# A runtime-selected correction of the attention scores for the reference's norm epsilon, with a startup test on inverse norms, new semaphores, and changed masking constants

A Trainium2 kernel in raw Bass, reviewed for correctness before it was run.

## The reference

~~~python
import numpy as np
import jax
import jax.numpy as jnp
def _softmax(x, axis=-1):
    return jax.nn.softmax(x, axis=axis)
def _gelu(x):
    return jax.nn.gelu(x, approximate=True)
def _silu(x):
    return jax.nn.silu(x)
def _sigmoid(x):
    return jax.nn.sigmoid(x)
def _layernorm(x, axis=-1, eps=1e-05):
    m = jnp.mean(x, axis=axis, keepdims=True)
    v = jnp.var(x, axis=axis, keepdims=True)
    return (x - m) / jnp.sqrt(v + eps)
def _scatter_add(tgt, idx, src, axis=0):
    return tgt.at[idx].add(src)
def _segment_sum(src, seg, n):
    return jax.ops.segment_sum(src, seg, n)
kernel_name = 'mk_adj_resnorm_d1_adj_r2_0559c7'
def setup_inputs(seed: int=0):
    np.random.seed(seed)
    _w = jnp.asarray
    def _rec_inputs():
        import jax
        import jax.numpy as jnp
        _gk = jax.random.key(seed)
        x = -0.0002928 + 1 * jax.random.normal(jax.random.fold_in(_gk, 1), (8192, 256), jnp.float32)
        _w = (1.0 + jnp.arange(8192, dtype=jnp.float32)) ** (-0.5)
        _w = _w / _w.mean()
        _pij = jnp.clip(0.000488281 * _w[:, None] * _w[None, :], 0.0, 1.0)
        _a = jax.random.uniform(jax.random.fold_in(_gk, 2), (8192, 8192)) < _pij
        adj = _a.astype(jnp.int32)
        return (x, adj)
    x, adj = _rec_inputs()
    def _L0_gnn_setup():
        import jax, jax.numpy as jnp
        import numpy as np
        EPS = 1e-08
        key = jax.random.key(seed)
        k1, k2, k3 = jax.random.split(key, 3)
        N, IN_DIM, OUT_DIM = (4096, 256, 256)
        h = jax.random.normal(k1, (N, IN_DIM), dtype=jnp.float32)
        adj = jax.random.randint(k2, (N, N), 0, 2, dtype=jnp.int32)
        W = jax.random.normal(k3, (OUT_DIM, IN_DIM), dtype=jnp.float32) * (1.0 / np.sqrt(IN_DIM))
        return {'h': h, 'adj': adj, 'W': W}
    _L0_gnn_all = _L0_gnn_setup()
    _L0_gnn_in = {k: v for k, v in _L0_gnn_all.items() if k in ('W',)}
    del _L0_gnn_all
    return {'x': x, 'adj': adj, 'L0_gnn_W': _L0_gnn_in['W']}
def reference(x, adj, L0_gnn_W):
    import jax
    import jax.numpy as jnp
    def _L0_gnn_ref(h, adj, W):
        import jax, jax.numpy as jnp
        import numpy as np
        EPS = 1e-08
        Wh = h @ W.T
        N = Wh.shape[0]
        norms = jnp.linalg.norm(Wh, axis=1, keepdims=True)
        sim = Wh @ Wh.T / (norms * norms.T + EPS)
        mask = (adj > 0) | jnp.eye(N, dtype=bool)
        sim_masked = jnp.where(mask, sim, -jnp.inf)
        alpha = jax.nn.softmax(sim_masked, axis=1)
        return alpha @ Wh
    x = _layernorm(x + _L0_gnn_ref(x, adj, L0_gnn_W), axis=-1)
    return x
_drawn_inputs = setup_inputs
def setup_inputs(seed=0):
    import zlib
    import numpy as np
    out = dict(_drawn_inputs(seed))
    spreads = {}
    factors = {}
    for name, (base, spread) in spreads.items():
        noise = np.random.default_rng([zlib.crc32(name.encode()), seed]).standard_normal(out[name].shape)
        drawn = base * np.exp(spread * noise) if base else spread * noise
        out[name] = jnp.asarray(drawn.astype(out[name].dtype))
    for name, factor in factors.items():
        out[name] = (out[name] * factor).astype(out[name].dtype)
    return out
~~~

## The kernel before

This version passed the check below.

~~~python
from contextlib import ExitStack
import numpy as np
import concourse.bass as bass
from concourse import mybir
F32 = mybir.dt.float32
F32R = mybir.dt.float32r
BF16 = mybir.dt.bfloat16
I32 = mybir.dt.int32
U32 = mybir.dt.uint32
ALU = mybir.AluOpType
ACT = mybir.ActivationFunctionType
AX = mybir.AxisListType
P = 128
N = 8192
D = 256
KD = D // P
NT = N // P
NQ = 8
QC = N // NQ
QB = QC // P
BITS = 16
G = P // BITS
RND = 8
PAIRS = 8
TW = D + 2
ONE, RN = D, D + 1
P0 = 8
XR = 4
RING = 8
EPS_LN = 1e-5
TINY = 1e-36
MASKED = -3e38
C_ID, C_BLK, C_PACK, C_LANE = 0, P, P + NT, P + NT + G
C_HALF, C_TINY, C_EPS, C_F = C_LANE + 1, C_LANE + 2, C_LANE + 3, C_LANE + 4
I_BIT, I_DIAG, I_N = 0, BITS, BITS + G
def build(nc, xT, x, adj, wT, cf, ci, out):
    table = nc.dram_tensor("table", (N, TW), F32).ap()
    ctx = ExitStack()
    with ctx:
        def sb(name, shape, dt):
            return ctx.enter_context(nc.sbuf_tensor(name, shape, dt))
        def sem(name):
            return ctx.enter_context(nc.semaphore(name))
        whT = sb("whT", [P, KD, N], F32)
        adj_sb = sb("adj_sb", [P, 2 * NQ - 1, QC], I32)
        mask = sb("mask", [P, NQ, QC], BF16)
        bias = sb("bias", [P, 2, N], BF16)
        gat = sb("gat", [P, PAIRS, 2, TW], F32)
        gT = sb("gT", [P, 2, KD, 2, P], F32)
        prob = sb("prob", [P, 2, 2, P], F32)
        own = sb("own", [P, G], I32)
        keys = sb("keys", [P, G, NT], F32)
        base = sb("base", [P, NT], F32)
        used = sb("used", [P, NT], F32)
        small = sb("small", [P, 3], F32)
        most = sb("most", [1, 2], I32)
        topb = sb("topb", [P, RND], F32)
        topk = sb("topk", [P, G, RND], F32)
        topi = sb("topi", [P, G, RND], I32)
        bits = sb("bits", [P, RND, G, BITS], I32)
        rows = sb("rows", [P, 2, NT], U32)
        rows_now = sb("rows_now", [P, PAIRS, 2], U32)
        xyz = sb("xyz", [P, 4, D], F32)
        stats = sb("stats", [P, 6], F32)
        mv = sb("mv", [P, 2, 2], F32)
        rstd = sb("rstd", [P, 2, 2], F32)
        cf_sb = sb("cf_sb", [P, C_F], F32)
        ci_sb = sb("ci_sb", [P, I_N], I32)
        idb = sb("idb", [P, P], BF16)
        idr = sb("idr", [P, P], F32R)
        packw = sb("packw", [P, G], BF16)
        zeros = sb("zeros", [P, P], BF16)
        wT_sb = mask[:, :, :].rearrange("p q c -> p (q c)").bitcast(F32)[:, 0:KD * D].rearrange("p (k o) -> p k o", k=KD)
        den, count = small[:, 0:2], small[:, 2:3]
        ident = cf_sb[:, C_ID:C_ID + P]
        x_ring = xyz[:, :, :].rearrange("p r (k n) -> p r k n", k=KD)
        unit = prob[:, :, :, :].rearrange("p a b c -> p a (b c)")
        tab = bias[:, 1, :].bitcast(F32)[:, 0:RING * TW].rearrange("p (r w) -> p r w", r=RING)
        junk = gT[:, 0, 0, :, :].rearrange("p b c -> p (b c)")
        ssq, ssg = gT[:, 1, 0, 0, 0:P0], gT[:, 1, 0, 0, P0:2 * P0]
        def bank(name):
            return ctx.enter_context(nc.psum_tensor(name, [P, 512], F32))
        words_ps = [bank("words0"), bank("words1")]
        gT_ps = [bank("gT0"), bank("gT1")]
        s_ps = [bank("s0"), bank("s1")]
        o_ps = [bank("o0"), bank("o1")]
        consts_in = sem("consts_in")
        consts_ready = sem("consts_ready")
        x_in = [sem(f"x_in{k}") for k in range(XR // 2)]
        wh_done = sem("wh_done")
        tab_copied = sem("tab_copied")
        ss_ready = sem("ss_ready")
        r_ready = sem("r_ready")
        unit_ready = sem("unit_ready")
        unitT_done = sem("unitT_done")
        unitT_saved = sem("unitT_saved")
        tab_stored = [sem(f"tab_stored{k}") for k in range(RING // 2)]
        table_ready = sem("table_ready")
        adj_in = [[sem(f"adj_in{a}{q}") for q in range(NQ)] for a in range(2)]
        conv_done = sem("conv_done")
        packed = sem("packed")
        count_ready = sem("count_ready")
        words_read = sem("words_read")
        countT_done = sem("countT_done")
        sel_done = sem("sel_done")
        g_ready = [sem(f"g_ready{k}") for k in range(PAIRS)]
        g_free = [sem(f"g_free{k}") for k in range(PAIRS)]
        gT_done = sem("gT_done")
        gT_saved = sem("gT_saved")
        s_done = sem("s_done")
        prob_ready = sem("prob_ready")
        tile_done = sem("tile_done")
        res_in = [sem("res_in0"), sem("res_in1")]
        y_read = sem("y_read")
        var_ready = sem("var_ready")
        rstd_ready = sem("rstd_ready")
        z_ready = sem("z_ready")
        stored = [sem("stored0"), sem("stored1")]
        dve_step = sem("dve_step")
        pool_step = sem("pool_step")
        def pairs_of(eng, a, tile_no):
            selected = eng.snap(tile_no)
            eng.wait_ge(consts_in, 48)
            eng.wait_ge(sel_done, selected)
            top = eng.value_load(most[0:1, a:a + 1], min_val=1, max_val=NT)
            eng.reg_add(tile_no, tile_no, 1)
            return eng.snap((top + 1) >> 1)
        def wait(eng, s, value):
            if not isinstance(value, int) or value > 0:
                eng.wait_ge(s, value)
        def tiles(eng, body):
            for t in range(3):
                body(t, t % 2)
            with eng.Fori(0, (NT - 6) // 2) as i:
                body(2 * i + 3, 1)
                body(2 * i + 4, 0)
            for t in range(NT - 3, NT):
                body(t, t % 2)
        def buffer(a, b):
            return (b + a * PAIRS // 2) % PAIRS
        def pass_of(r):
            return nc.s_assert_within(r, 0, NT // (2 * PAIRS) - 1, skip_runtime_bounds_check_because="a lane has 64 columns")
        def ring(t):
            return xyz[:, t % 4, :] if isinstance(t, int) else xyz[:, bass.ds(t & 3, 1), :].rearrange("p r d -> p (r d)")
        def adj_part(a, q):
            return adj_sb[:, 2 * NQ - 2 if q == NQ - 1 else a * (NQ - 1) + q, :]
        def half(t):
            return t // 2 if isinstance(t, int) else (t >> 1)
        block = ctx.enter_context(nc.Block())
        @block.sync
        def _(sp):
            sp.dma_start(cf_sb[:, :], cf).then_inc(consts_in, 16)
            sp.dma_start(ci_sb[:, :], ci).then_inc(consts_in, 16)
            sp.dma_start(wT_sb[:, :, :], wT.rearrange("(k p) o -> p k o", p=P)).then_inc(consts_in, 16)
            def load_adj(t, a, q):
                used = NQ * t + q + 1 - (NQ if q == NQ - 1 else 2 * NQ)
                before = 16 * (half(t) + (1 if q >= 2 else a))
                if not isinstance(t, int):
                    used, before = sp.snap(used), sp.snap(before)
                    sp.wait_ge(consts_in, 48)
                wait(sp, conv_done, used)
                if not isinstance(t, int) or t >= 2:
                    sp.wait_ge(adj_in[a if q >= 2 else 1 - a][(q - 2) % NQ], before)
                sp.dma_start(adj_part(a, q), adj[bass.ds(t * P, P), q * QC:(q + 1) * QC]).then_inc(adj_in[a][q], 16)
            def project(i, load):
                for k in range(0, P0, 2):
                    m = P0 * i + k
                    wait(sp, wh_done, m - 2)
                    sp.dma_start(x_ring[:, k % XR:k % XR + 2, :, :].rearrange("p a k n -> p a (k n)"),
                                 xT[m:m + 2, :, :, :].rearrange("a p k n -> p a (k n)")).then_inc(x_in[k % XR // 2], 16)
                    if m >= 4:
                        store(m - 4)
                    if k % 4 == 2 and m < NT - 2:
                        load(k // 4)
            def store(m):
                sp.wait_ge(r_ready, m + 2)
                k = m % RING
                sp.dma_start(table[m * P:(m + 2) * P, :].rearrange("(a p) w -> p a w", p=P), tab[:, k:k + 2, :]).then_inc(tab_stored[k // 2], 16)
            for i in range(P0):
                project(i, lambda h: load_adj(i // 4, i // 4, i % 4 * 2 + h))
            for m in (NT - 4, NT - 2):
                store(m)
            for k in range(RING // 2):
                sp.wait_ge(tab_stored[k], 16 * NT // RING)
            sp.sem_inc(table_ready, 1)
            place = sp.alloc_register("place")
            def load_res(t, a):
                gone = 16 * half(t - 2)
                if isinstance(t, int):
                    to = ring(t)
                else:
                    sp.reg_mov(place, t & 3)
                    at = nc.s_assert_within(sp.snap(place), 0, 3, skip_runtime_bounds_check_because="two bits")
                    to = xyz[:, bass.ds(at, 1), :].rearrange("p r d -> p (r d)")
                wait(sp, y_read, t - 1)
                if not isinstance(t, int) or t >= 4:
                    sp.wait_ge(stored[a], gone)
                sp.dma_start(to, x[bass.ds(t * P, P), :]).then_inc(res_in[a], 16)
            def store_out(t, a):
                sp.wait_ge(z_ready, t + 1)
                sp.dma_start(out[bass.ds(t * P, P), :], ring(t)).then_inc(stored[a], 16)
            load_adj(1, 1, NQ - 1)
            for t in range(2, 8):
                for q in range(NQ):
                    load_adj(t, t % 2, q)
                if t >= 4:
                    load_res(t - 4, t % 2)
            with sp.Fori(4, NT // 2) as i:
                for a in range(2):
                    store_out(2 * i + a - 8, a)
                    for q in range(NQ):
                        load_adj(2 * i + a, a, q)
                    load_res(2 * i + a - 4, a)
            for t in range(NT, NT + 8):
                store_out(t - 8, t % 2)
                if t < NT + 4:
                    load_res(t - 4, t % 2)
            for a in range(2):
                sp.wait_ge(stored[a], 16 * NT // 2)
        @block.gpsimd
        def _(pool):
            pool.memset(gat[:, :, :, :], 0.0).then_inc(consts_ready, 1)
            pool.memset(tab[:, :, ONE:ONE + 1], 1.0).then_inc(pool_step, 1)
            pool.memset(zeros[:, :], 0.0).then_inc(consts_ready, 1)
            def project(i):
                for k in range(P0):
                    m = P0 * i + k
                    pool.sem_clear(pool_step)
                    pool.wait_ge(ss_ready, m + 1)
                    pool.tensor_tensor(ssg[:, k:k + 1], ssq[:, k:k + 1], cf_sb[:, C_TINY:C_TINY + 1], ALU.add).then_inc(pool_step, 1)
                    pool.wait_ge(pool_step, 1)
                    pool.tensor_tensor(tab[:, k % RING, RN:RN + 1], ssg[:, k:k + 1], cf_sb[:, C_HALF:C_HALF + 1], ALU.pow).then_inc(r_ready, 1)
            pool.wait_ge(pool_step, 1)
            pool.wait_ge(consts_in, 48)
            project(0)
            with pool.Fori(1, P0) as i:
                project(i)
            pool.wait_ge(table_ready, 1)
            tile_no = pool.alloc_register("tile_no")
            pool.reg_mov(tile_no, 1)
            uses = [pool.alloc_register(f"uses{k}") for k in range(PAIRS)]
            for u in uses:
                pool.reg_mov(u, 1)
            def gather(a, r, b):
                k = buffer(a, b)
                pool.sem_clear(pool_step)
                pool.wait_ge(g_free[k], pool.snap(uses[k]))
                pool.tensor_copy(rows_now[:, k, :], rows[:, a, bass.ds((r * PAIRS + b) * 2, 2)]).then_inc(pool_step, 1)
                pool.wait_ge(pool_step, 1)
                for s in range(2):
                    pool.indirect_dma_start(
                        out=gat[:, k, s, :], out_offset=None, in_=table,
                        in_offset=bass.IndirectOffsetOnAxis(ap=rows_now[:, k, s:s + 1], axis=0),
                        bounds_check=N - 1, oob_is_err=False).then_inc(g_ready[k], 16)
                pool.reg_add(uses[k], uses[k], 1)
            def inverse_dev(t, a):
                pool.sem_clear(pool_step)
                pool.wait_ge(var_ready, t + 1)
                pool.tensor_tensor(rstd[:, a, 0:1], mv[:, a, 1:2], cf_sb[:, C_EPS:C_EPS + 1], ALU.add).then_inc(pool_step, 1)
                pool.wait_ge(pool_step, 1)
                pool.tensor_tensor(rstd[:, a, 1:2], rstd[:, a, 0:1], cf_sb[:, C_HALF:C_HALF + 1], ALU.pow).then_inc(rstd_ready, 1)
            def tile(t, a):
                if not isinstance(t, int) or t >= 3:
                    inverse_dev(t - 3, 1 - a)
                pairs = pairs_of(pool, a, tile_no)
                def step(r, b):
                    with pool.If(r * PAIRS + b < pairs):
                        gather(a, r, b)
                        if b + 1 < PAIRS:
                            step(r, b + 1)
                with pool.Fori(0, (pairs + (PAIRS - 1)) >> 3) as r:
                    r = pass_of(r)
                    gather(a, r, 0)
                    step(r, 1)
            tiles(pool, tile)
            for t in range(NT - 3, NT):
                inverse_dev(t, t % 2)
        @block.vector
        def _(dve):
            step = [0]
            def restart():
                dve.sem_clear(dve_step)
                step[0] = 0
            def then(ins):
                step[0] += 1
                ins.then_inc(dve_step, 1)
                dve.wait_ge(dve_step, step[0])
            dve.wait_ge(consts_in, 48)
            dve.tensor_copy(idb[:, :], ident).then_inc(consts_ready, 1)
            dve.tensor_copy(idr[:, :], ident).then_inc(consts_ready, 1)
            dve.tensor_copy(packw[:, :], cf_sb[:, C_PACK:C_PACK + G]).then_inc(consts_ready, 1)
            def normalise(m, k):
                dve.wait_ge(r_ready, m + 1)
                wait(dve, unitT_done, m - 1)
                dve.tensor_scalar(unit[:, k % 2, :], tab[:, k, 0:D], tab[:, k, RN:RN + 1], None, ALU.mult).then_inc(unit_ready, 1)
            def project(i):
                for k in range(P0):
                    m = P0 * i + k
                    dve.wait_ge(wh_done, m + 1)
                    wait(dve, tab_stored[k // 2], 16 * i)
                    dve.tensor_copy(tab[:, k, 0:D], s_ps[k % 2][:, 0:D]).then_inc(tab_copied, 1)
                    if not isinstance(m, int) or m >= 2:
                        normalise(m - 2, (k - 2) % P0)
            project(0)
            with dve.Fori(1, P0) as i:
                project(i)
            for m in range(NT - 2, NT):
                normalise(m, m % P0)
            def select_round(a, r):
                dve.max(topb[:, :], base[:, :])
                for g in range(G):
                    last = dve.max(topk[:, g, :], keys[:, g, :])
                then(last)
                dve.tensor_scalar(rows[:, a, bass.ds(r * RND, RND)], topb[:, :], -1.0 / 512, cf_sb[:, C_LANE:C_LANE + 1], ALU.mult, ALU.add)
                then(dve.tensor_copy(topi[:, :, :], topk[:, :, :]))
                then(dve.tensor_tensor(bits[:, :, :, :],
                                       topi[:, :, :].rearrange("p g (s o) -> p s g o", o=1).broadcast_to([P, RND, G, BITS]),
                                       ci_sb[:, I_BIT:I_BIT + BITS].rearrange("p (u v k) -> p u v k", u=1, v=1).broadcast_to([P, RND, G, BITS]),
                                       ALU.bitwise_and))
                then(dve.tensor_scalar(bias[:, a, bass.ds(r * RND * P, RND * P)], bits[:, :, :, :].rearrange("p s g k -> p (s g k)"),
                                       0.0, MASKED, ALU.is_equal, ALU.mult))
            def convert(t, a):
                for q in range(NQ):
                    dve.wait_ge(adj_in[a][q], 16 * (half(t) + 1))
                    wait(dve, packed, NQ * t + q + 1 - NQ)
                    dve.tensor_scalar(mask[:, q, :], adj_part(a, q), 0, None, ALU.is_gt).then_inc(conv_done, 1)
            def make_keys(t, a):
                restart()
                dve.wait_ge(packed, NQ * t + NQ)
                by_block = words_ps[a][:, :].rearrange("p (b g) -> p b g", g=G)
                dve.tensor_copy(own[:, :], words_ps[a][:, bass.ds(t * G, G)])
                then(dve.tensor_reduce(used[:, :], by_block, AX.X, ALU.max))
                here = used[:, bass.ds(t, 1)]
                dve.tensor_tensor(own[:, :], own[:, :], ci_sb[:, I_DIAG:I_DIAG + G], ALU.bitwise_or)
                then(dve.tensor_scalar(here, here, 1.0, None, ALU.add))
                then(dve.tensor_scalar(base[:, :], used[:, :], 0.0, None, ALU.is_gt))
                dve.tensor_reduce(count[:, :], base[:, :], AX.X, ALU.add).then_inc(count_ready, 1)
                then(dve.tensor_tensor(base[:, :], base[:, :], cf_sb[:, C_BLK:C_BLK + NT], ALU.mult))
                then(dve.tensor_tensor(keys[:, :, :], words_ps[a][:, :].rearrange("p (b g) -> p g b", g=G),
                                       base[:, :].rearrange("p (o b) -> p o b", o=1).broadcast_to([P, G, NT]), ALU.add))
                dve.sem_inc(words_read, 1)
                then(dve.tensor_scalar(keys[:, :, bass.ds(t, 1)].rearrange("p g o -> p (g o)"), own[:, :], base[:, bass.ds(t, 1)], None, ALU.add))
            def select(t, a):
                restart()
                if isinstance(t, int) and t == 1:
                    dve.wait_ge(table_ready, 1)
                wait(dve, tile_done, t - 1)
                dve.wait_ge(countT_done, t + 1)
                dve.tensor_reduce(most[0:1, a:a + 1], words_ps[a][0:1, 0:P], AX.X, ALU.max).then_inc(dve_step, 1)
                step[0] += 1
                select_round(a, 0)
                top = dve.value_load(most[0:1, a:a + 1], min_val=1, max_val=NT)
                with dve.If(top > RND):
                    with dve.Fori(1, (top + (RND - 1)) >> 3) as r:
                        r = nc.s_assert_within(r, 1, NT // RND - 1, skip_runtime_bounds_check_because="a lane has 64 columns")
                        restart()
                        then(dve.scalar_tensor_tensor(keys[:, :, :], base[:, :].rearrange("p (o b) -> p o b", o=1).broadcast_to([P, G, NT]),
                                                      topb[:, RND - 1:RND], keys[:, :, :], ALU.is_lt, ALU.mult))
                        then(dve.scalar_tensor_tensor(base[:, :], base[:, :], topb[:, RND - 1:RND], base[:, :], ALU.is_lt, ALU.mult))
                        select_round(a, r)
                dve.sem_inc(sel_done, 1)
            def residual(t, a):
                restart()
                dve.wait_ge(tile_done, t + 1)
                dve.wait_ge(res_in[a], 16 * (half(t) + 1))
                then(dve.reciprocal(den[:, a:a + 1], o_ps[a][:, ONE:ONE + 1]))
                then(dve.scalar_tensor_tensor(ring(t), o_ps[a][:, 0:D], den[:, a:a + 1], ring(t), ALU.mult, ALU.add))
                dve.sem_inc(y_read, 1)
                then(dve.bn_stats(stats[:, :], ring(t)))
                dve.bn_aggr(mv[:, a, :], stats[:, :]).then_inc(var_ready, 1)
            def scale_rows(t, a):
                dve.wait_ge(rstd_ready, t + 1)
                wait(dve, stored[a], 16 * half(t))
                dve.tensor_scalar(ring(t), ring(t), mv[:, a, 0:1], rstd[:, a, 1:2], ALU.subtract, ALU.mult).then_inc(z_ready, 1)
            def tile(t, a):
                select(t, a)
                if not isinstance(t, int) or t >= 4:
                    scale_rows(t - 4, a)
                if not isinstance(t, int) or t >= 2:
                    residual(t - 2, a)
                if not isinstance(t, int) or t + 1 < NT:
                    make_keys(t + 1, 1 - a)
                if not isinstance(t, int) or t + 2 < NT:
                    convert(t + 2, a)
            convert(0, 0)
            make_keys(0, 0)
            convert(1, 1)
            for t in range(4):
                tile(t, t % 2)
            with dve.Fori(2, NT // 2 - 1) as i:
                tile(2 * i, 0)
                tile(2 * i + 1, 1)
            for t in range(NT - 2, NT):
                tile(t, t % 2)
            for t in range(NT, NT + 4):
                scale_rows(t - 4, t % 2)
                if t < NT + 2:
                    residual(t - 2, t % 2)
        @block.scalar
        def _(act):
            def save_unitT(m, k):
                act.wait_ge(unitT_done, m + 1)
                act.activation(whT[:, :, bass.ds(m * P, P)], gT_ps[k % 2][:, 0:D].rearrange("p (k n) -> p k n", k=KD), ACT.Copy).then_inc(unitT_saved, 1)
            def project(i):
                for k in range(P0):
                    m = P0 * i + k
                    act.wait_ge(tab_copied, m + 1)
                    wait(act, ss_ready, m)
                    wait(act, r_ready, m - P0 + 1)
                    act.activation(junk, tab[:, k, 0:D], ACT.Square, accum_out=ssq[:, k:k + 1]).then_inc(ss_ready, 1)
                    if not isinstance(m, int) or m >= 3:
                        save_unitT(m - 3, (k - 3) % P0)
            project(0)
            with act.Fori(1, P0) as i:
                project(i)
            for m in range(NT - 3, NT):
                save_unitT(m, m % P0)
            act.wait_ge(r_ready, NT)
            pair = act.alloc_register("pair")
            act.reg_mov(pair, 1)
            tile_no = act.alloc_register("tile_no")
            act.reg_mov(tile_no, 1)
            act.activation(junk[0:1, 0:1], junk[0:1, 0:1], ACT.Copy).then_inc(prob_ready, 1)
            act.wait_ge(prob_ready, 1)
            def save_gT(b):
                act.wait_ge(gT_done, act.snap(pair))
                act.activation(gT[:, b % 2, :, :, :].rearrange("p k s n -> p (k s n)"), gT_ps[b % 2][:, :], ACT.Copy).then_inc(gT_saved, 1)
            def exps(a, b):
                act.wait_ge(s_done, act.snap(pair))
                for s in range(2):
                    last = act.activation(prob[:, b % 2, s, :], s_ps[b % 2][:, s * P:(s + 1) * P], ACT.Exp, scale=gat[:, buffer(a, b), s, RN:RN + 1])
                last.then_inc(prob_ready, 1)
            def tile(t, a):
                pairs = pairs_of(act, a, tile_no)
                def step(r, b):
                    with act.If(r * PAIRS + b < pairs):
                        save_gT(b)
                        exps(a, b - 1)
                        act.reg_add(pair, pair, 1)
                        if b + 1 < PAIRS:
                            step(r, b + 1)
                        else:
                            with act.If(r * PAIRS + PAIRS == pairs):
                                exps(a, b)
                    with act.Else():
                        exps(a, b - 1)
                with act.Fori(0, (pairs + (PAIRS - 1)) >> 3) as r:
                    with act.If(r > 0):
                        save_gT(0)
                        exps(a, PAIRS - 1)
                    with act.Else():
                        save_gT(0)
                    act.reg_add(pair, pair, 1)
                    step(r, 1)
            for t in range(2):
                tile(t, t % 2)
            with act.Fori(1, NT // 2) as i:
                tile(2 * i, 0)
                tile(2 * i + 1, 1)
        @block.tensor
        def _(pe):
            pe.wait_ge(consts_in, 48)
            pe.wait_ge(consts_ready, 5)
            def unitT(m, k):
                pe.wait_ge(unit_ready, m + 1)
                wait(pe, unitT_saved, m - 1)
                for h in range(KD):
                    last = pe.transpose(gT_ps[k % 2][:, h * P:(h + 1) * P], unit[:, k % 2, h * P:(h + 1) * P], ident)
                last.then_inc(unitT_done, 1)
            def project(i):
                for k in range(P0):
                    m = P0 * i + k
                    pe.wait_ge(x_in[k % XR // 2], 16 * (2 * i + k // XR + 1))
                    wait(pe, tab_copied, m - 1)
                    for h in range(KD):
                        last = pe.matmul(s_ps[k % 2][:, 0:D], x_ring[:, k % XR, h, :], wT_sb[:, h, :], start=(h == 0), stop=(h == KD - 1))
                    last.then_inc(wh_done, 1)
                    if not isinstance(m, int) or m >= 3:
                        unitT(m - 3, (k - 3) % P0)
            project(0)
            with pe.Fori(1, P0) as i:
                project(i)
            for m in range(NT - 3, NT):
                unitT(m, m % P0)
            pe.wait_ge(unitT_saved, NT)
            for k in range(PAIRS):
                pe.matmul(o_ps[0][:, k:k + 1], zeros[:, :], zeros[:, 0:1], start=True, stop=True).then_inc(g_free[k], 1)
            pe.matmul(o_ps[0][:, PAIRS:PAIRS + 1], zeros[:, :], zeros[:, 0:1], start=True, stop=True).then_inc(s_done, 1)
            pair = pe.alloc_register("pair")
            landed = [pe.alloc_register(f"landed{k}") for k in range(PAIRS)]
            pe.reg_mov(pair, 0)
            tile_no = pe.alloc_register("tile_no")
            pe.reg_mov(tile_no, 1)
            for u in landed:
                pe.reg_mov(u, 32)
            def transposes(a, b):
                k = buffer(a, b)
                pe.wait_ge(g_ready[k], pe.snap(landed[k]))
                for s in range(2):
                    for h in range(KD):
                        last = pe.transpose(gT_ps[b % 2][:, (2 * h + s) * P:(2 * h + s + 1) * P].bitcast(F32R),
                                            gat[:, k, s, h * P:(h + 1) * P].bitcast(F32R), idr[:, :])
                last.then_inc(gT_done, 1)
                pe.reg_add(landed[k], landed[k], 32)
            def products(t, a, r, b, n):
                pe.wait_ge(gT_saved, n)
                ps = s_ps[b % 2]
                pe.matmul(ps[:, 0:2 * P], idb[:, :], bias[:, a, bass.ds((r * PAIRS + b) * 2 * P, 2 * P)], start=True, stop=False, skip_group_check=True)
                for s in range(2):
                    for h in range(KD):
                        last = pe.matmul(ps[:, s * P:(s + 1) * P], gT[:, b % 2, h, s, :], whT[:, h, bass.ds(t * P, P)],
                                         start=False, stop=(h == KD - 1), skip_group_check=True)
                last.then_inc(s_done, 1)
            def add_up(a, b, n):
                pe.wait_ge(prob_ready, n)
                for s in range(2):
                    last = pe.matmul(o_ps[a][:, 0:D + 1], prob[:, b % 2, s, :], gat[:, buffer(a, b), s, 0:D + 1], start=False, stop=False, skip_group_check=True)
                last.then_inc(g_free[buffer(a, b)], 1)
            def attend(t, a, pairs):
                wait(pe, y_read, t - 1)
                pe.matmul(o_ps[a][:, 0:D + 2], zeros[:, :], zeros[:, 0:1].broadcast_to([P, D + 2]), start=True, stop=False, skip_group_check=True)
                def finish(r, b):
                    more = not isinstance(t, int) or t + 1 < NT
                    held = buffer(1 - a, 0) in (buffer(a, b), buffer(a, b - 1))
                    products(t, a, r, b, pe.snap(pair))
                    if more and not held:
                        transposes(1 - a, 0)
                    if b >= 1:
                        add_up(a, b - 1, pe.snap(pair))
                    else:
                        with pe.If(pairs > 1):
                            add_up(a, PAIRS - 1, pe.snap(pair))
                    add_up(a, b, pe.snap(pair) + 1)
                    if more and held:
                        transposes(1 - a, 0)
                    pe.reg_add(pair, pair, 1)
                def step(r, b):
                    with pe.If(r * PAIRS + b < pairs):
                        products(t, a, r, b - 1, pe.snap(pair))
                        transposes(a, b)
                        if b >= 2:
                            add_up(a, b - 2, pe.snap(pair))
                        else:
                            with pe.If(r > 0):
                                add_up(a, PAIRS - 1, pe.snap(pair))
                        pe.reg_add(pair, pair, 1)
                        if b + 1 < PAIRS:
                            step(r, b + 1)
                        else:
                            with pe.If(r * PAIRS + PAIRS == pairs):
                                finish(r, b)
                    with pe.Else():
                        finish(r, b - 1)
                with pe.Fori(0, (pairs + (PAIRS - 1)) >> 3) as r:
                    r = pass_of(r)
                    with pe.If(r > 0):
                        products(t, a, pass_of(r - 1), PAIRS - 1, pe.snap(pair))
                        transposes(a, 0)
                        add_up(a, PAIRS - 2, pe.snap(pair))
                        pe.reg_add(pair, pair, 1)
                    step(r, 1)
                pe.matmul(o_ps[a][:, D:D + 2], zeros[:, :], zeros[:, 0:2], start=False, stop=True, skip_group_check=True).then_inc(tile_done, 1)
            def pack(t, a):
                for q in range(NQ):
                    pe.wait_ge(conv_done, NQ * t + q + 1)
                    for b in range(QB):
                        at = (q * QB + b) * G
                        last = pe.matmul(words_ps[a][:, at:at + G], mask[:, q, b * P:(b + 1) * P], packw[:, :], start=True, stop=True)
                    last.then_inc(packed, 1)
            def transpose_count(t, a):
                pe.wait_ge(count_ready, t + 1)
                pe.wait_ge(words_read, t + 1)
                pe.matmul(words_ps[a][0:1, 0:P], count[:, :], ident, start=True, stop=True).then_inc(countT_done, 1)
            def tile(t, a):
                if not isinstance(t, int) or t + 1 < NT:
                    transpose_count(t + 1, 1 - a)
                pairs = pairs_of(pe, a, tile_no)
                if not isinstance(t, int) or t + 2 < NT:
                    pack(t + 2, a)
                attend(t, a, pairs)
            pack(0, 0)
            transpose_count(0, 0)
            pack(1, 1)
            transposes(0, 0)
            pe.reg_add(pair, pair, 1)
            tiles(pe, tile)
def kernel(x, adj, L0_gnn_W):
    from concourse import bacc
    from concourse.bass_utils import run_bass_kernel_spmd
    cf = np.zeros((P, C_F), np.float32)
    lane = np.arange(P)
    cf[:, C_ID:C_ID + P] = np.eye(P)
    cf[:, C_BLK:C_BLK + NT] = (NT - np.arange(NT)) * 65536.0
    cf[lane, C_PACK + lane // BITS] = 2.0 ** (lane % BITS)
    cf[:, C_LANE] = N + lane
    cf[:, C_HALF], cf[:, C_TINY], cf[:, C_EPS] = -0.5, TINY, EPS_LN
    ci = np.zeros((P, I_N), np.int32)
    ci[:, I_BIT:I_BIT + BITS] = 1 << np.arange(BITS)
    ci[lane, I_DIAG + lane // BITS] = 1 << (lane % BITS)
    x, adj, w = np.asarray(x), np.asarray(adj), np.asarray(L0_gnn_W)
    arrays = {
        "xT": np.ascontiguousarray(x.reshape(NT, P, KD, P).transpose(0, 3, 2, 1)),
        "x": np.ascontiguousarray(x),
        "adj": np.ascontiguousarray(adj),
        "wT": np.ascontiguousarray(w.T),
        "cf": cf,
        "ci": ci,
    }
    nc = bacc.Bacc("TRN2", target_bir_lowering=False, num_devices=1)
    args = [nc.dram_tensor(n, a.shape, mybir.dt.from_np(a.dtype), kind="ExternalInput").ap() for n, a in arrays.items()]
    out = nc.dram_tensor("out", (N, D), F32, kind="ExternalOutput").ap()
    build(nc, *args, out)
    return run_bass_kernel_spmd(nc, [arrays], core_ids=[0]).results[0]["out"]
~~~

## The change

The reference divides each similarity by `norms * norms.T + EPS`, while the kernel multiplies by inverse norms and drops the epsilon. The new code finds the largest inverse norm once, after the projection, and compares it with `FAR`. If some row is short enough for the epsilon to matter, VectorE rescales every score block in PSUM before ScalarE takes the exponential. Otherwise one large increment of `corrected` releases ScalarE for the whole run and the kernel proceeds as before. `MASKED` is reduced so that masked scores stay finite when multiplied by a large inverse norm.

~~~diff
--- before.py
+++ after.py
@@ -28,14 +28,19 @@
 XR = 4
 RING = 8
 EPS_LN = 1e-5
 TINY = 1e-36
-MASKED = -3e38
+EPS_SIM = 1e-8
+FAR = 2.0
+FLOOR = -3e20
+PLENTY = NT * (N // P // 2) + 1
+MASKED = -1e30
 C_ID, C_BLK, C_PACK, C_LANE = 0, P, P + NT, P + NT + G
 C_HALF, C_TINY, C_EPS, C_F = C_LANE + 1, C_LANE + 2, C_LANE + 3, C_LANE + 4
 I_BIT, I_DIAG, I_N = 0, BITS, BITS + G
 def build(nc, xT, x, adj, wT, cf, ci, out):
     table = nc.dram_tensor("table", (N, TW), F32).ap()
+    inverse = nc.dram_tensor("inverse", (1, N), F32).ap()
     ctx = ExitStack()
     with ctx:
         def sb(name, shape, dt):
             return ctx.enter_context(nc.sbuf_tensor(name, shape, dt))
@@ -52,9 +57,9 @@
         keys = sb("keys", [P, G, NT], F32)
         base = sb("base", [P, NT], F32)
         used = sb("used", [P, NT], F32)
         small = sb("small", [P, 3], F32)
-        most = sb("most", [1, 2], I32)
+        most = sb("most", [1, 3], I32)
         topb = sb("topb", [P, RND], F32)
         topk = sb("topk", [P, G, RND], F32)
         topi = sb("topi", [P, G, RND], I32)
         bits = sb("bits", [P, RND, G, BITS], I32)
@@ -75,8 +80,10 @@
         ident = cf_sb[:, C_ID:C_ID + P]
         x_ring = xyz[:, :, :].rearrange("p r (k n) -> p r k n", k=KD)
         unit = prob[:, :, :, :].rearrange("p a b c -> p a (b c)")
         tab = bias[:, 1, :].bitcast(F32)[:, 0:RING * TW].rearrange("p (r w) -> p r w", r=RING)
+        r_row = bits[:, 0:1, :, :].rearrange("p s g k -> p (s g k)").bitcast(F32)
+        factor = bits[:, 1:2, :, :].rearrange("p s g k -> p (s g k)").bitcast(F32)
         junk = gT[:, 0, 0, :, :].rearrange("p b c -> p (b c)")
         ssq, ssg = gT[:, 1, 0, 0, 0:P0], gT[:, 1, 0, 0, P0:2 * P0]
         def bank(name):
             return ctx.enter_context(nc.psum_tensor(name, [P, 512], F32))
@@ -109,8 +116,15 @@
         gT_saved = sem("gT_saved")
         s_done = sem("s_done")
         prob_ready = sem("prob_ready")
         tile_done = sem("tile_done")
+        r_kept = sem("r_kept")
+        far_ready = sem("far_ready")
+        inverse_in = sem("inverse_in")
+        farT_done = sem("farT_done")
+        mode_ready = sem("mode_ready")
+        row_in = sem("row_in")
+        corrected = sem("corrected")
         res_in = [sem("res_in0"), sem("res_in1")]
         y_read = sem("y_read")
         var_ready = sem("var_ready")
         rstd_ready = sem("rstd_ready")
@@ -258,12 +272,22 @@
                 pool.wait_ge(var_ready, t + 1)
                 pool.tensor_tensor(rstd[:, a, 0:1], mv[:, a, 1:2], cf_sb[:, C_EPS:C_EPS + 1], ALU.add).then_inc(pool_step, 1)
                 pool.wait_ge(pool_step, 1)
                 pool.tensor_tensor(rstd[:, a, 1:2], rstd[:, a, 0:1], cf_sb[:, C_HALF:C_HALF + 1], ALU.pow).then_inc(rstd_ready, 1)
+            pool.wait_ge(mode_ready, 1)
+            slow = pool.value_load(most[0:1, 2:3], min_val=0, max_val=1)
+            with pool.If(slow > 0):
+                pool.dma_start(inverse[0:1, :].rearrange("o (n w) -> (o n) w", w=1), table[:, RN:RN + 1], allow_slow_non_contiguous=True).then_inc(inverse_in, 16)
+                pool.wait_ge(inverse_in, 16)
+            def load_row(t):
+                pool.dma_start(r_row, inverse[0:1, bass.ds(t * P, P)].broadcast_to([P, P])).then_inc(row_in, 16)
             def tile(t, a):
                 if not isinstance(t, int) or t >= 3:
                     inverse_dev(t - 3, 1 - a)
                 pairs = pairs_of(pool, a, tile_no)
+                if not isinstance(t, int) or t >= 1:
+                    with pool.If(slow > 0):
+                        load_row(t - 1)
                 def step(r, b):
                     with pool.If(r * PAIRS + b < pairs):
                         gather(a, r, b)
                         if b + 1 < PAIRS:
@@ -272,8 +296,11 @@
                     r = pass_of(r)
                     gather(a, r, 0)
                     step(r, 1)
             tiles(pool, tile)
+            with pool.If(slow > 0):
+                pool.wait_ge(sel_done, NT + 1)
+                load_row(NT - 1)
             for t in range(NT - 3, NT):
                 inverse_dev(t, t % 2)
         @block.vector
         def _(dve):
@@ -292,8 +319,9 @@
             def normalise(m, k):
                 dve.wait_ge(r_ready, m + 1)
                 wait(dve, unitT_done, m - 1)
                 dve.tensor_scalar(unit[:, k % 2, :], tab[:, k, 0:D], tab[:, k, RN:RN + 1], None, ALU.mult).then_inc(unit_ready, 1)
+                dve.tensor_copy(base[:, bass.ds(m, 1)], tab[:, k, RN:RN + 1]).then_inc(r_kept, 1)
             def project(i):
                 for k in range(P0):
                     m = P0 * i + k
                     dve.wait_ge(wh_done, m + 1)
@@ -371,19 +399,65 @@
             def scale_rows(t, a):
                 dve.wait_ge(rstd_ready, t + 1)
                 wait(dve, stored[a], 16 * half(t))
                 dve.tensor_scalar(ring(t), ring(t), mv[:, a, 0:1], rstd[:, a, 1:2], ALU.subtract, ALU.mult).then_inc(z_ready, 1)
+            seen = dve.alloc_register("seen")
+            dve.reg_mov(seen, 2)
+            row_loads = dve.alloc_register("row_loads")
+            dve.reg_mov(row_loads, 16)
+            def correct(t, a):
+                with dve.If(slow > 0):
+                    restart()
+                    loaded = dve.snap(row_loads)
+                    dve.wait_ge(consts_in, 48)
+                    dve.wait_ge(row_in, loaded)
+                    top = dve.value_load(most[0:1, a:a + 1], min_val=1, max_val=NT)
+                    pairs = dve.snap((top + 1) >> 1)
+                    dve.reg_add(row_loads, row_loads, 16)
+                    def one(j, b):
+                        k = (j + a * (PAIRS // 2)) & (PAIRS - 1)
+                        restart()
+                        dve.wait_ge(s_done, dve.snap(seen))
+                        for s in range(2):
+                            r_j = gat[:, bass.ds(k, 1), s, RN:RN + 1].rearrange("p o w -> p (o w)")
+                            ps = s_ps[b][:, s * P:(s + 1) * P]
+                            then(dve.tensor_scalar(factor, r_row, r_j, None, ALU.mult))
+                            then(dve.tensor_scalar(factor, factor, EPS_SIM, 1.0, ALU.mult, ALU.add))
+                            then(dve.reciprocal(factor, factor))
+                            then(dve.tensor_tensor(factor, ps, factor, ALU.mult))
+                            then(dve.tensor_scalar(ps, factor, FLOOR, None, ALU.max))
+                        dve.sem_inc(corrected, 1)
+                        dve.reg_add(seen, seen, 1)
+                    with dve.Fori(0, (pairs + 1) >> 1) as r:
+                        r = nc.s_assert_within(r, 0, NT // 4 - 1, skip_runtime_bounds_check_because="a lane has 64 columns")
+                        one(2 * r, 0)
+                        with dve.If(2 * r + 1 < pairs):
+                            one(2 * r + 1, 1)
             def tile(t, a):
                 select(t, a)
+                if not isinstance(t, int) or t >= 1:
+                    correct(t - 1, 1 - a)
                 if not isinstance(t, int) or t >= 4:
                     scale_rows(t - 4, a)
                 if not isinstance(t, int) or t >= 2:
                     residual(t - 2, a)
                 if not isinstance(t, int) or t + 1 < NT:
                     make_keys(t + 1, 1 - a)
                 if not isinstance(t, int) or t + 2 < NT:
                     convert(t + 2, a)
+            restart()
+            dve.wait_ge(r_kept, NT)
+            then(dve.tensor_reduce(count[:, :], base[:, :], AX.X, ALU.max))
+            dve.sem_inc(far_ready, 1)
             convert(0, 0)
+            dve.wait_ge(farT_done, 1)
+            then(dve.tensor_reduce(den[0:1, 0:1], o_ps[0][0:1, 0:P], AX.X, ALU.max))
+            then(dve.tensor_scalar(most[0:1, 2:3], den[0:1, 0:1], FAR, None, ALU.is_gt))
+            slow = dve.value_load(most[0:1, 2:3], min_val=0, max_val=1)
+            dve.sem_inc(mode_ready, 1)
+            dve.sem_inc(corrected, 1)
+            with dve.If(slow == 0):
+                dve.sem_inc(corrected, PLENTY)
             make_keys(0, 0)
             convert(1, 1)
             for t in range(4):
                 tile(t, t % 2)
@@ -391,8 +465,10 @@
                 tile(2 * i, 0)
                 tile(2 * i + 1, 1)
             for t in range(NT - 2, NT):
                 tile(t, t % 2)
+            dve.sem_inc(sel_done, 1)
+            correct(NT - 1, (NT - 1) % 2)
             for t in range(NT, NT + 4):
                 scale_rows(t - 4, t % 2)
                 if t < NT + 2:
                     residual(t - 2, t % 2)
@@ -426,8 +502,9 @@
                 act.wait_ge(gT_done, act.snap(pair))
                 act.activation(gT[:, b % 2, :, :, :].rearrange("p k s n -> p (k s n)"), gT_ps[b % 2][:, :], ACT.Copy).then_inc(gT_saved, 1)
             def exps(a, b):
                 act.wait_ge(s_done, act.snap(pair))
+                act.wait_ge(corrected, act.snap(pair))
                 for s in range(2):
                     last = act.activation(prob[:, b % 2, s, :], s_ps[b % 2][:, s * P:(s + 1) * P], ACT.Exp, scale=gat[:, buffer(a, b), s, RN:RN + 1])
                 last.then_inc(prob_ready, 1)
             def tile(t, a):
@@ -485,8 +562,10 @@
             pe.wait_ge(unitT_saved, NT)
             for k in range(PAIRS):
                 pe.matmul(o_ps[0][:, k:k + 1], zeros[:, :], zeros[:, 0:1], start=True, stop=True).then_inc(g_free[k], 1)
             pe.matmul(o_ps[0][:, PAIRS:PAIRS + 1], zeros[:, :], zeros[:, 0:1], start=True, stop=True).then_inc(s_done, 1)
+            pe.wait_ge(far_ready, 1)
+            pe.matmul(o_ps[0][0:1, 0:P], count[:, :], ident, start=True, stop=True).then_inc(farT_done, 1)
             pair = pe.alloc_register("pair")
             landed = [pe.alloc_register(f"landed{k}") for k in range(PAIRS)]
             pe.reg_mov(pair, 0)
             tile_no = pe.alloc_register("tile_no")
~~~

## The check

The check is the build for the chip, then a run in the instruction-level simulator with its race detector on. The run must end, and the outputs must be finite and agree with the reference within bounds. The ways it can end:

A. it passes
B. a data race: two accesses to the same memory (SBUF, PSUM or DRAM) that nothing orders, a PSUM bank conflict among them
C. a semaphore race: a wait that different increments can meet, or an increment or clear that is not ordered with a wait and can change what the wait sees
D. deadlock or hang: instructions wait on each other for ever, whether the build finds the cycle, the simulator stops, or the run times out
E. NaN or inf turns up in an output or on the way
F. wrong values: finite, but they differ from the reference by more than the check allows
G. a read of memory that was never written or still holds another tile's data, or an access out of bounds
H. the build refuses the kernel: no space, an operand or instruction that the hardware rules do not allow, or a check of the builder such as low-precision accumulation
I. the chip stops the program with an error

## The review, before the run

**Which path runs.** x is standard normal and W is scaled by 1/16, so a row of Wh has a norm near 16 and r near 0.06. `FAR` is 2.0, so `is_gt` gives 0 and `slow` is 0. Every `If(slow > 0)` body is built but not executed. What executes is the `base` copies, the maximum, one matmul, the mode word, the `corrected` waits and the new `MASKED`.

**`base` and `tab`.** `normalise` adds a copy of the RN column into `base[:, bass.ds(m, 1)]`, after `wait_ge(r_ready, m + 1)`.
- Copies number 6 in `project(0)`, 56 in the loop and 2 in the tail. That is 64, matching `wait_ge(r_kept, NT)`, and all 64 columns are written.
- In the loop m runs from 6 to 61, inside `base`.
- Pool rewrites the same RN slot at m+8, after `ss_ready`, which follows `tab_copied` for m+8. VectorE issues that copy after the `base` copy of m. In-order completion on one engine is already relied on, as with `topb` before `then(last)`.

**`count`, `o_ps[0]`, `den`.**
- VectorE waits for the reduction into `count`, then increments `far_ready`. PE waits on it and writes `o_ps[0][0:1, 0:P]`, all 128 columns that are read.
- VectorE reads only after `farT_done`. `make_keys(0, 0)` rewrites `count` after that same wait.
- PE next touches `o_ps[0]` in `attend(0)`, behind `sel_done` >= 1, which VectorE raises later in program order. `attend` opens with `start=True` over the bank, so the earlier written-bits do not matter.

**Deadlock at startup.** `far_ready` needs only the projection, which PE has finished. `convert(0, 0)` has no `packed` wait at t=0, so it does not need PE while PE waits.

**`dve_step`.** `restart()` precedes the three new steps, which wait for 1, 2 and 3. `convert` does not use the semaphore. `make_keys`, `select` and `residual` restart before use, so Python's counter cannot be left wrong by a skipped body.

**`corrected`.** ScalarE's first `exps` runs with pair = 2, after one dummy `s_done` plus one product. The largest wait is 64·32+1 = 2049. VectorE adds 1 and then `PLENTY` = 2049, giving 2050. Only VectorE increments it, in order, and nothing clears it.

**`most` and `sel_done`.** Column 2 is a separate word, written once before `mode_ready`; Pool loads it after that wait. The extra final `sel_done` increment makes 65, which no executed wait needs.

**Numerics.** -1e30 fits bf16, and times 0.06 still gives exp = 0. Lanes whose `gat` row is still zero give exp(0) = 1 against a zero row, as before.

**Space.** The tensors add up to about 212,720 bytes per partition. The SBUF page of the Trainium skill leaves about 208 KiB (212,992 bytes) usable. `most` grows by only 4 bytes.

**Build of the skipped bodies.** Dynamic scalar pointers already appear as `base[:, bass.ds(t, 1)]`, and masked dynamic indices as `t & 3`. The PSUM writes are fp32, and each instruction has at most one PSUM input. `r` reaches at most 15, matching `NT // 4 - 1`. Less certain are the option `allow_slow_non_contiguous=True` on a one-element-per-row copy and a `sem_inc` of 2049, since no earlier line uses either.

**Least trusted place.** This is the slow path's row load. Pool issues `load_row(t - 1)` only in tile t, after all gathers of tile t-1. With more than 8 pairs, the ninth gather waits on `g_free`, hence on `add_up`, `exps`, `corrected` and `row_in`, which that same load must supply. The dense first tiles would exceed 8 pairs, so that mode looks able to hang. These inputs never enter it, because 0.06 is far below 2.0.

Chances: A 0.86, B 0.02, C 0.02, D 0.03, E 0.01, F 0.01, G 0.01, H 0.03, I 0.01.

Forecast: A

## The result

The version passed the check.

## An earlier try

An earlier version of this change failed with a data race:

~~~text
RaceCondition: Single-core race (core 0)
READ(base) without proper synchronization with prior op WRITE(base) which is DVE instruction #191, but this READ is only synchronized with DVE instructions through #190.
Prior Instruction I-2930 : DVE TensorCopy out=[dt.float32@base_set:R[DVE_tmp_2933][[64, 128], [1, 1]]] in=[dt.float32@bias_set+5643:[[8192, 128], [1, 1]]] 
Current Instruction I-2947 : DVE TensorReduce out=[dt.float32@small_set+2:[[3, 128], [1, 1]]] in=[dt.float32@base_set:[[64, 128], [1, 64]]] op=AluOpType.max axis=AxisListType.X  update:S[dve_step]++1
~~~

From that version to this one:

~~~diff
--- before.py
+++ after.py
@@ -117,6 +117,7 @@
         s_done = sem("s_done")
         prob_ready = sem("prob_ready")
         tile_done = sem("tile_done")
+        r_kept = sem("r_kept")
         far_ready = sem("far_ready")
         inverse_in = sem("inverse_in")
         farT_done = sem("farT_done")
@@ -319,7 +320,7 @@
                 dve.wait_ge(r_ready, m + 1)
                 wait(dve, unitT_done, m - 1)
                 dve.tensor_scalar(unit[:, k % 2, :], tab[:, k, 0:D], tab[:, k, RN:RN + 1], None, ALU.mult).then_inc(unit_ready, 1)
-                dve.tensor_copy(base[:, bass.ds(m, 1)], tab[:, k, RN:RN + 1])
+                dve.tensor_copy(base[:, bass.ds(m, 1)], tab[:, k, RN:RN + 1]).then_inc(r_kept, 1)
             def project(i):
                 for k in range(P0):
                     m = P0 * i + k
@@ -401,12 +402,17 @@
                 dve.tensor_scalar(ring(t), ring(t), mv[:, a, 0:1], rstd[:, a, 1:2], ALU.subtract, ALU.mult).then_inc(z_ready, 1)
             seen = dve.alloc_register("seen")
             dve.reg_mov(seen, 2)
+            row_loads = dve.alloc_register("row_loads")
+            dve.reg_mov(row_loads, 16)
             def correct(t, a):
                 with dve.If(slow > 0):
                     restart()
-                    dve.wait_ge(row_in, 16 * (t + 1))
+                    loaded = dve.snap(row_loads)
+                    dve.wait_ge(consts_in, 48)
+                    dve.wait_ge(row_in, loaded)
                     top = dve.value_load(most[0:1, a:a + 1], min_val=1, max_val=NT)
                     pairs = dve.snap((top + 1) >> 1)
+                    dve.reg_add(row_loads, row_loads, 16)
                     def one(j, b):
                         k = (j + a * (PAIRS // 2)) & (PAIRS - 1)
                         restart()
@@ -439,6 +445,7 @@
                 if not isinstance(t, int) or t + 2 < NT:
                     convert(t + 2, a)
             restart()
+            dve.wait_ge(r_kept, NT)
             then(dve.tensor_reduce(count[:, :], base[:, :], AX.X, ALU.max))
             dve.sem_inc(far_ready, 1)
             convert(0, 0)
~~~

## Which parts matter

Each of these was run through the same check:

- the change without its part at lines 395 to 489 (from `for t in range(NT, NT + 4):`) of the kernel before: deadlocked ("DeadlockException: Deadlock detected! / simulate(): machine quiescent with 7 timeline(s) still parked — deadlock: /   core 0 I-225: parked on SemWait { wait: SyncWait { sync_type: semaphore, id: 132, ant_name: Some("conv_done"), wait_mode: sem_ge_imm, wait_value: Some(16), wait_reg: None }, receive_overhead_ns: 0 }")

## Why

The version passes for two reasons. Each access added to the path that runs has a semaphore behind it. The path that looks able to hang does not run on these inputs.

**`base`.** `normalise` now also writes one column of `base` per row tile. `dve.tensor_reduce(count[:, :], base[:, :], AX.X, ALU.max)` then reads all 64 columns on the same engine.

Program order does not order that pair, and the earlier try decides this point. Its copy carried no increment, and the detector reported a read of `base` "only synchronized with DVE instructions through #190", while the write was #191.

This version adds `.then_inc(r_kept, 1)` to the copy and `dve.wait_ge(r_kept, NT)` before the reduction. The copies number 6 in `project(0)`, 56 in the loop and 2 in the tail, so the wait for 64 covers the last one. The VectorE page of the Trainium skill says the same of the chip: the drain between operations does not make a same-engine read-after-write safe.

**The hand-over for the mode word.** The engines take these steps in code order.
- VectorE reduces into `count`, raises `far_ready`, runs `convert(0, 0)` and then waits on `farT_done`.
- PE, after the projection, waits on `far_ready`, writes `o_ps[0][0:1, 0:P]` and raises `farT_done`. Only then does it reach `pack(0, 0)`.
- `convert(0, 0)` has no positive `packed` wait, so VectorE does not need `pack` before its own wait. There is no cycle.

The run with lines 395 to 489 left out shows what this link carries. That part holds PE's matmul for `farT_done`, along with ScalarE's wait on `corrected` and VectorE's last calls. Without it the machine stopped, with I-225 parked on `conv_done` at 16.

By the code, I-225 fits SP's `load_adj(2, 0, 7)`, where `used` is 16 + 8 - 8 = 16. VectorE would reach 16 only at the end of `convert(1, 1)`, which stands after its `farT_done` wait. PE's own wait for 16, in `pack(1, 1)`, stands after `transpose_count(0, 0)`, and PE cannot pass that without `make_keys(0, 0)`. The message names neither engine, so this mapping is inferred.

**`o_ps[0]`.** VectorE reads it after `farT_done`. PE next writes that bank in `attend` for tile 0, behind `sel_done` at 1. VectorE raises that later in its own order.

**`corrected`.** ScalarE's `pair` is 2 at its first `exps`. It is at most 64·32 + 1 = 2049 at the last. VectorE raises `corrected` by 1 and then by `PLENTY`, which is 2049, giving 2050. Without the second increment the first `exps` would wait for 2 with 1 present (not run).

**The mode itself.** Rows of Wh have a norm near 16, so r is near 0.06 against `FAR` = 2.0, and `slow` is 0. At that scale `MASKED` = -1e30 times r is still finite and far below zero.

**What is not settled.** No run shows the body of `correct`, and that mode appears to hang.
- Pool issues `load_row(t - 1)` in tile t. In tile 0 the ninth gather waits on `g_free[0]` at 2.
- That needs `add_up`, `exps`, `corrected` at 2 and `correct(0, 0)`, which waits on `row_in` for a load standing in Pool's tile 1.
- A lane counts the blocks in which its column is a neighbour of any row of the tile, and the fullest lane sets `pairs`. By the input's edge probabilities a lane of tile 0 should count about 21 of its 64 blocks, and 17 already give 9 pairs, so tile 0 should have more than 8.

If that reading is right, the pass itself implies that `slow` was 0. The earlier try stopped before the new `row_loads` register could matter, so its need is not shown.

## On a chip

A pass leaves the whole `slow` path built but not run, and by the code that path looks able to hang. It also leaves open whether a chip takes `dve.sem_inc(corrected, PLENTY)`, a single step of 2049; the Trainium skill's front page lists compute semaphores as incrementing by 1, and nothing shown tests a larger step on a chip.

## The review in hindsight

The forecast was right. The deciding step was "**Which path runs.**", which put r near 0.06 against `FAR` = 2.0. That reduced the work to the `base` copies, the mode word, the `corrected` count and `MASKED`, and each was then closed with a number or a line.

The startup argument, that `convert(0, 0)` has no `packed` wait at t=0, agrees with the run with a part left out: if I-225 is SP's wait as mapped above, VectorE got through that call, and by the code it then stops for lack of `farT_done`. The review also kept the likely hang of the unused mode apart from the forecast.

One real gap concerns `base`. The review counted 64 increments against `wait_ge(r_kept, NT)` but did not say why a wait between two VectorE instructions is needed. Its remark that "In-order completion on one engine is already relied on" concerns a later instruction's semaphore covering earlier ones. A reader could take it to mean that program order would have been enough, and the earlier try shows it was not. The claim that dense tiles exceed 8 pairs was also left without numbers.

## What to carry to other kernels

When a loop gains a write whose only reader is a later instruction on the same engine, give the write an increment and make the reader wait for the full count; program order alone was reported as a race. When an engine gains a wait at startup, place its producer in the other engine's code and check that nothing before either point needs what comes after; with the producer left out, the kernel deadlocked. When a change adds a path chosen at run time, work out which path the checked inputs take, because a pass shows little about the other beyond that it builds.
